# A change to a kernel

A Trainium2 kernel in raw Bass. Each change is traced through the code before it is run; then its result is given, and at the end why.

## The inputs

From the reference program:

~~~python
kernel_name = 'mk_metaformer_d4_conv_nchw256_r4_406051'
~~~

The reference program's inputs, by name, type and shape:

~~~text
x: float32 [8, 64, 16, 16]
L0_conv_Wq: float32 [64, 64]
L0_conv_bq: float32 [64]
L0_conv_Wk: float32 [64, 64]
L0_conv_bk: float32 [64]
L0_conv_Wv: float32 [128, 64]
L0_conv_bv: float32 [128]
L0_conv_Wf: float32 [64, 64]
L0_conv_bf: float32 [64]
L0_conv_bn_gamma: float32 [64]
L0_conv_bn_beta: float32 [64]
L0_conv_bn_mean: float32 [64]
L0_conv_bn_var: float32 [64]
L0_ffn_router_w: float32 [8, 64]
L0_ffn_w1: float32 [8, 64, 64]
L0_ffn_b1: float32 [8, 64]
L0_ffn_w2: float32 [8, 64, 64]
L0_ffn_b2: float32 [8, 64]
L1_conv_qkv_w: float32 [192, 64]
L1_conv_qkv_b: float32 [192]
L1_conv_fc_w: float32 [4, 4]
L1_conv_fc_b: float32 [4]
L1_conv_ln_g: float32 [16]
L1_conv_ln_b: float32 [16]
L1_conv_proj_w: float32 [64, 64]
L1_conv_proj_b: float32 [64]
L1_ffn_gate_w: float32 [64, 16]
L1_ffn_gate_b: float32 [16]
L1_ffn_w1: float32 [16, 64, 128]
L1_ffn_w2: float32 [16, 64, 128]
L1_ffn_w3: float32 [16, 128, 64]
L2_conv_phi_w: float32 [24, 256]
L2_conv_phi_b: float32 [24]
L2_conv_rms_w: float32 [256]
L2_conv_alpha_pre: float32 [1]
L2_conv_alpha_post: float32 [1]
L2_conv_alpha_res: float32 [1]
L2_conv_conv_w: float32 [64, 64, 3, 3]
L2_conv_conv_b: float32 [64]
L2_ffn_router_w: float32 [8, 64]
L2_ffn_w1: float32 [8, 64, 64]
L2_ffn_b1: float32 [8, 64]
L2_ffn_w2: float32 [8, 64, 64]
L2_ffn_b2: float32 [8, 64]
L3_conv_codebook: float32 [256, 64]
L3_ffn_gate_w: float32 [64, 8]
L3_ffn_gate_b: float32 [8]
L3_ffn_W1: float32 [8, 64, 128]
L3_ffn_b1: float32 [8, 128]
L3_ffn_W2: float32 [8, 128, 64]
L3_ffn_b2: float32 [8, 64]
~~~

## The kernel

This version passes the check below. Parts that the changes do not touch are left out, as marked.

~~~python
import concourse.bass as bass
from concourse import mybir
from contextlib import ExitStack
B, C, H, W = 8, 64, 16, 16
P = 128
NT = B * H * W // P
HALF = NT // 2
NPIX = H * W
DILS = (1, 2, 4, 8)
PADX = 8
CODES = 256
EPS_C, EPS_T = 1e-6, 1e-5
MOE = [dict(E=8, D2=64, act="gelu", skip=True, norm=True, swiglu=False),
       dict(E=16, D2=128, act="silu", skip=False, norm=True, swiglu=True),
       dict(E=8, D2=64, act="gelu", skip=True, norm=True, swiglu=False),
       dict(E=8, D2=128, act="gelu", skip=False, norm=False, swiglu=False)]
PACKS = {
    "x": [("xT", P, NT * C)],
    "c0": [("wqkv", P, 256), ("bqkv", P, 256), ("ident", P, P), ("headmask", P, 128),
           ("headmean", P, P), ("blockmask", P, 16), ("wf", P, 64), ("bf", P, 64), ("bng", P, 64), ("bnb", P, 64),
           ("bnm", P, 64), ("bnv", P, 64)],
    "c1": [("xR", P, NT * C)],
# ... lines 23 to 35 left out
STAGED = ("m0", "m1", "m2", "m3")
WSCALE = 64.0
CSCALE = 16.0
SPREAD = [0, 2]
DIRECT = [1, 3]
SPLIT = [("c0", "wqkv"), ("r", "rw0"), ("m0", "w1_0"), ("l1", "qkvw"), ("r", "rw1"), ("m1", "w1_1"),
         ("m1", "wu_1"), ("m1", "w2_1"), ("l2", "convw"), ("r", "rw2"), ("m2", "w1_2"), ("l2", "cbT"),
         ("r", "rw3"), ("m3", "w1_3"), ("m3", "w2_3")]
SPLIT_COLS = 512
PACK_OF = {name: pk for pk, name in SPLIT}
HIGHS = ["wqkv", "w1_1", "wu_1", "w2_1", "rw0", "w1_0", "qkvw", "rw1", "rw2", "w1_2", "rw3", "w1_3", "w2_3",
         "convw", "cbT"]
POOL_SCALED = ["wqkv", "w1_1", "wu_1"]
POOL_LOWS = POOL_SCALED + ["convw", "cbT"]
VEC_LOWS = [name for name in HIGHS if name not in POOL_LOWS]
HALF_PACK = [("identh", P, P), ("rowshift", P, 3 * P), ("sel0", 16, 4 * P), ("sel3", 16, 8 * P)]
def pack_columns(spec):
    at, where = 0, {}
    for name, rows, cols in spec:
        where[name] = (at, rows, cols)
        at += cols
    return where, at
def metaformer(nc: bass.Bass, dram, codebook, out):
    fp32, fp16, i32, u32 = mybir.dt.float32, mybir.dt.float16, mybir.dt.int32, mybir.dt.uint32
    ALU = mybir.AluOpType
    ACT = mybir.ActivationFunctionType
    AX = mybir.AxisListType.X
    ctx = ExitStack()
    with ctx:
        def sb(name, shape, dt=fp32):
            return ctx.enter_context(nc.sbuf_tensor(name, shape, dt))
        def sem(name):
            return ctx.enter_context(nc.semaphore(name))
        packs, K = {}, {}
        kvx_mem = sb("kvx_mem", [P, 3 * (NT + 2 * PADX) * 2 * C])
        staged_at = NT * 256
        for pk, spec in PACKS.items():
            where, width = pack_columns(spec)
            if pk in STAGED:
                packs[pk] = kvx_mem[:, staged_at:staged_at + width]
                staged_at += width
            else:
                packs[pk] = sb("pack_" + pk, [P, width])[:, :]
            for name, (at, rows, cols) in where.items():
# ... lines 80 to 84 left out
        WH, WL = {}, {}
        for _, name in SPLIT + [("", "mix"), ("", "projs")]:
            cols = K[name].shape[1] if name in K else 64
            WH[name] = sb(name + "_high", [P, cols], fp16)[:, :]
            WL[name] = sb(name + "_low", [P, cols], fp16)[:, :]
# ... lines 90 to 162 left out
        DEPTH = 8
        HIGH_LAG, LAG, PLAIN_LAG, TURNED_LAG = 2, 5, 3, 2
        ring = DEPTH * 512
        g = kvx_mem[:, 0:ring].rearrange("p (a c) -> p a c", a=DEPTH)
        gw = kvx_mem[:, ring:2 * ring].rearrange("p (a c) -> p a c", a=DEPTH)
        gh = kvx_mem[:, 2 * ring:5 * ring // 2].bitcast(fp16).rearrange("p (a c) -> p a c", a=DEPTH)
        gl = kvx_mem[:, 5 * ring // 2:3 * ring].bitcast(fp16).rearrange("p (a c) -> p a c", a=DEPTH)
        acc_out = big[:, 0:512].rearrange("p (a n) -> p a n", a=2)
        b2low = sb("b2low", [16, 65])
        b2both = sb("b2both", [16, 64], fp16)
        bank = [ctx.enter_context(nc.psum_tensor(f"bank{i}", [P, 512], fp32)) for i in range(8)]
        loaded = {pk: sem("loaded_" + pk) for pk in packs}
        S = {n: sem(n) for n in (
            "vec_step src_ready high_ready low_ready halves_T chan_act chan_vec weight_scaled weight_high weight_low_pool weight_low_vec "
            "consts_set qkv_out qkv_in sq_ready qk_normed q_T q_chan kv_out kv_sq "
            "norm_begun kvn_out heads_ready gate_out gmax_ready gexp_ready gated wf_in wf_out "
            "logits_out sub_ready exp_ready comb_ready comb_T comb_act comb_vec b2_ready "
            "h_out act_out cb_out weighted out_added routed b2_both acc_copied acc_T base_ready unit_high unit_low_vec unit_low_pool second_out acc_in "
            "logit_product logit_summed value_product tap_row_summed kv1_out kv1_in shift_out shift_in att_sub att_exp mix_set mix_out pb_out pbias_in "
            "cent_ready fsq_ready proj_out "
            "pads_set stack_T stack_act xsum_ready pool_out phis_ready poolT_in co_out cz_ready "
            "ce_ready post_ready bias_added conv_out conv_scaled conv_added cb_sq norm_out norm_set z_squared zz_ready dot_out nd_ready max_ready idx_ready gathered0 gathered1 gathered2 gathered3 stored").split()}
        block = ctx.enter_context(nc.Block())
        chunks = 4
        SPL = ["ln0", "ln1", "ln2", "stk", "fln", "ln3", "ln4", "ln5", "ln6", "ln7"]
        TRN = [x for x in SPL if x != "ln4"]
        units = [m["E"] * m["D2"] // P for m in MOE]
        first_unit = [chunks * sum(units[:m]) for m in range(4)]
        def spreads(m):
            return chunks * sum(units[a] for a in SPREAD if a < m)
        def added_before(m):
            return chunks * sum(units[a] for a in DIRECT if a < m)
        def low_on_pool(m, k):
            return MOE[m]["swiglu"] or k % 2 == 1
        def lows(m, k, pool):
            before = sum(low_on_pool(a, b) == pool for a in DIRECT if a < m for b in range(chunks * units[a]))
            return before + sum(low_on_pool(m, b) == pool for b in range(k + 1))
        AFTER_MOE = ("ln2", "ln4", "ln6")
        LOGIT_ORDER = [(r, i) for r in (1, 0, 2) for i in range(4)]
        SUMMED_BY_TENSOR = 0
        SHIFTS = [(i, r) for r in (0, 2) for i in range(4)]
        slots = [big[:, 768 * n:768 * n + 768] for n in range(6)] + \
                [pool_prod[:, 768 * n:768 * n + 768] for n in range(3)]
        logit_slots = [slots[4 + n % 4] for n in range(4)] + slots[0:4] + [slots[4 + n % 4] for n in range(4)]
        def taps(r, i, a, c0, c1):
            first = kvx[:, r, PADX - DILS[i]:PADX - DILS[i] + NT, a, c0:c1]
            (part, parts), (tile, tiles), (one, cols) = first.ap
            return bass.AP(first.tensor, first.offset,
                           [[part, parts], [DILS[i] * tile, 3], [tile, tiles], [one, cols]])
        @block.sync
        def _(sp):
            for pk in ("x", "r", "m1", "l2", "m3"):
                sp.dma_start(packs[pk], dram[pk]).then_inc(loaded[pk], 16)
            for c in range(chunks):
                sp.wait_ge(S["out_added"], added_before(3) + units[3] * (c + 1))
                t = slice(4 * c, 4 * c + 4)
                sp.dma_start(out[:, t, :], res[:, t, :]).then_inc(S["stored"], 16)
            sp.wait_ge(S["stored"], 16 * chunks)
        @block.gpsimd
        def _(pool):
            def scale_weights(names):
                for name in names:
                    pool.wait_ge(loaded[PACK_OF[name]], 16)
                    if name not in POOL_SCALED:
                        pool.wait_ge(S["weight_high"], HIGHS.index(name) + 1)
                    nc.gpsimd.tensor_scalar(K[name], K[name], WSCALE, 1.0, ALU.mult, ALU.mult)\
                        .then_inc(S["weight_scaled"], 1)
            def weight_lows(names):
                for name in names:
                    pool.wait_ge(S["weight_high"], HIGHS.index(name) + 1)
                    cols = K[name].shape[1]
                    pool.wait_ge(S["weight_scaled"], POOL_LOWS.index(name) + 1)
                    for at in range(0, cols, SPLIT_COLS):
                        part = slice(at, min(at + SPLIT_COLS, cols))
                        last = nc.gpsimd.tensor_tensor(WL[name][:, part], K[name][:, part], WH[name][:, part],
                                                       ALU.subtract)
                    last.then_inc(S["weight_low_pool"], 1)
            nc.gpsimd.memset(zrow[:, :], 0.0).then_inc(S["consts_set"], 1)
            nc.gpsimd.memset(probe[:, :], 0.0).then_inc(S["consts_set"], 1)
            nc.gpsimd.memset(minus[:, :], -WSCALE / 2).then_inc(S["consts_set"], 1)
            scale_weights(["wqkv"])
            weight_lows(["wqkv"])
            scale_weights(["w1_1", "wu_1"])
            weight_lows(["w1_1", "wu_1"])
            def with_skip(m):
                pool.wait_ge(S["src_ready"], chunks * (SPL.index(f"ln{2 * m + 1}") + 1))
                nc.gpsimd.tensor_tensor(base[:, :, :], res[:, :, :], xn[:, :, :], ALU.add).then_inc(S["base_ready"], 1)
            def unit_lows(m):
                for k in range(chunks * units[m]):
                    if low_on_pool(m, k):
                        n = first_unit[m] + k
                        pool.wait_ge(S["unit_high"], added_before(m) + k + 1)
                        nc.gpsimd.tensor_tensor(gl[:, n % DEPTH, :], gw[:, n % DEPTH, :], gh[:, n % DEPTH, :],
                                                ALU.subtract).then_inc(S["unit_low_pool"], 1)
            def plain_lows():
                pool.wait_ge(S["routed"], 1)
                for k in range(chunks * units[3]):
                    if low_on_pool(3, k):
                        n = first_unit[3] + k
                        pool.wait_ge(S["unit_high"], added_before(3) + k + 1)
                        nc.gpsimd.tensor_tensor(gl[:, n % DEPTH, :], g[:, n % DEPTH, :], gh[:, n % DEPTH, :],
                                                ALU.subtract).then_inc(S["unit_low_pool"], 1)
            with_skip(0)
            scale_weights(["convw", "cbT"])
            weight_lows(["convw", "cbT"])
            pool.wait_ge(S["second_out"], chunks * units[0])
            for x in (0, PADX + NT):
                nc.gpsimd.memset(kvx[:, :, x:x + PADX, :, :].rearrange("p r x a c -> p r (x a c)"), 0.0)\
                    .then_inc(S["pads_set"], 1)
            unit_lows(1)
            nc.gpsimd.tensor_tensor(cb2, K["cbT"], K["cbT"], ALU.mult).then_inc(S["cb_sq"], 1)
            pool.wait_ge(S["post_ready"], 1)
            nc.gpsimd.tensor_tensor(base[:, :, :], res[:, :, :],
                                    cbs[:, :].unsqueeze(1).broadcast_to([P, NT, C]), ALU.add)\
                .then_inc(S["bias_added"], 1)
            pool.wait_ge(S["bias_added"], 1)
            pool.wait_ge(S["conv_scaled"], 2)
            nc.gpsimd.tensor_tensor(base[:, :, :], base[:, :, :], fx[:, :, :], ALU.add).then_inc(S["conv_added"], 1)
            with_skip(2)
            for x in range(NT):
                pool.wait_ge(S["idx_ready"], x + 1)
                nc.gpsimd.indirect_dma_start(
                    out=zq[:, x, :], out_offset=None, in_=codebook,
                    in_offset=bass.IndirectOffsetOnAxis(ap=ix8[:, x, 0:1], axis=0))\
# ... lines 287 to 289 left out
        def _(act):
            for pk in ("c0", "half", "c1", "m0", "l1", "m2", "w2"):
                act.dma_start(packs[pk], dram[pk]).then_inc(loaded[pk], 16)
            def high(name, c, src=xn):
                act.wait_ge(S["src_ready"], chunks * SPL.index(name) + c + 1)
                nc.scalar.activation(xt[:, 4 * c:4 * c + 4, 0, :], src[:, 4 * c:4 * c + 4, :], ACT.Copy)\
                    .then_inc(S["high_ready"], 1)
            def split(name, between=None):
                src = {"stk": stk, "fln": fx}.get(name, xn)
                for c in range(2 if name in AFTER_MOE else 0, chunks):
                    high(name, c, src)
                if between:
                    between()
                if name in TRN:
                    act.wait_ge(S["halves_T"], 2 * TRN.index(name) + 1)
                    nc.scalar.activation(xs[:, 0:1024], bank[6][:, :].bitcast(fp16), ACT.Copy)\
                        .then_inc(S["chan_act"], 1)
            def copy_out(m, c):
                done = SPREAD.index(m) * chunks + c
                act.wait_ge(S["second_out"], first_unit[m] + units[m] * (c + 1))
                if done >= 2:
                    act.wait_ge(S["acc_T"], done - 1)
                nc.scalar.activation(acc_out[:, c % 2, :], bank[6 + c % 2][:, 0:256], ACT.Copy)\
                    .then_inc(S["acc_copied"], 1)
            def load_table(function):
                act.wait_ge(S["consts_set"], 2)
                nc.scalar.activation(probe[:, 1:2], probe[:, 0:1], function)
            def moe(m):
                cfg = MOE[m]
                E = cfg["E"]
                for h in range(2):
                    act.wait_ge(S["sub_ready"], 2 * m + h + 1)
                    t = slice(HALF * h, HALF * h + HALF)
                    nc.scalar.activation(rp[:, t, 0:E], rl[:, t, 0:E], ACT.Exp).then_inc(S["exp_ready"], 1)
                load_table(ACT.Silu if cfg["swiglu"] else ACT.Gelu)
                if m in SPREAD:
                    act.wait_ge(S["comb_T"], 2 * SPREAD.index(m) + 1)
                    nc.scalar.activation(cT[0:2 * E, 0:1024], bank[4][0:2 * E, :].bitcast(fp16), ACT.Copy)\
                        .then_inc(S["comb_act"], 1)
                N = chunks * units[m]
                if m == 3:
                    for k in range(N):
                        n = first_unit[m] + k
                        act.wait_ge(S["h_out"], n + 1)
                        if n >= DEPTH:
                            act.wait_ge(S["second_out"], n - DEPTH + 1)
                        for dst, done in ((g, "act_out"), (gh, "unit_high")):
                            nc.scalar.activation(dst[:, n % DEPTH, :], bank[k % 4][:, :], ACT.Gelu,
                                                 bias=K["b1_3"][:, k % units[m]:k % units[m] + 1],
                                                 scale=1 / WSCALE).then_inc(S[done], 1)
                    return
                if m in SPREAD:
                    for k in range(N):
                        n = first_unit[m] + k
                        act.wait_ge(S["h_out"], n + 1)
                        if n >= DEPTH:
                            act.wait_ge(S["second_out"], n - DEPTH + 1)
                        nc.scalar.activation(g[:, n % DEPTH, :], bank[k % 4][:, :], ACT.Gelu,
                                             bias=K[f"b1_{m}"][:, k % units[m]:k % units[m] + 1],
                                             scale=1 / WSCALE).then_inc(S["act_out"], 1)
                        if k >= 6 and (k - 6) % units[m] == 0:
                            copy_out(m, (k - 6) // units[m])
                    copy_out(m, chunks - 1)
                    high(f"ln{2 * m + 2}", 0)
                    high(f"ln{2 * m + 2}", 1)
                    return
                for k in range(N + LAG + 1):
                    n = first_unit[m] + k
                    if k == N + 3:
                        high(f"ln{2 * m + 2}", 0)
                        high(f"ln{2 * m + 2}", 1)
                    if k < N:
                        act.wait_ge(S["h_out"], n + 1)
                        if n >= DEPTH:
                            act.wait_ge(S["second_out"], n - DEPTH + 1)
                        nc.scalar.activation(g[:, n % DEPTH, :], bank[k % 2][:, :], ACT.Silu, scale=1 / WSCALE)\
                            .then_inc(S["act_out"], 1)
                    if HIGH_LAG <= k < N + HIGH_LAG:
                        n -= HIGH_LAG
                        act.wait_ge(S["weighted"], n + 1)
                        nc.scalar.activation(gh[:, n % DEPTH, :], gw[:, n % DEPTH, :], ACT.Copy)\
                            .then_inc(S["unit_high"], 1)
            def weight_high(name):
                if name in POOL_SCALED:
                    act.wait_ge(S["weight_scaled"], POOL_SCALED.index(name) + 1)
                else:
                    act.wait_ge(loaded[PACK_OF[name]], 16)
                nc.scalar.activation(WH[name], K[name], ACT.Copy, scale=1.0 if name in POOL_SCALED else WSCALE)\
                    .then_inc(S["weight_high"], 1)
            def square(n):
                act.wait_ge(S["qkv_in"], n + 1)
                nc.scalar.activation(big[:, 256 * n:256 * n + 256].rearrange("p (t c) -> p t c", c=P),
                                     qkv[:, 2 * n:2 * n + 2, 0:P], ACT.Square).then_inc(S["sq_ready"], 1)
# ... lines 383 to 443 left out
            def squares(h):
                nc.scalar.activation(fq[:, 8 * h:8 * h + 8, :], xn[:, 8 * h:8 * h + 8, :], ACT.Square)\
                    .then_inc(S["z_squared"], 1)
# ... lines 447 to 458 left out
        def _(dve):
            V = nc.vector
            steps = [0]
            def seq(ins):
                steps[0] += 1
                ins.then_inc(S["vec_step"], 1)
                dve.wait_ge(S["vec_step"], steps[0])
            def bc(ap, n):
                return ap.unsqueeze(len(ap.shape)).broadcast_to(list(ap.shape) + [n])
            def row(ap, n):
                return ap.unsqueeze(1).broadcast_to([ap.shape[0], n] + list(ap.shape[1:]))
            def rsqrt(dst, src, n):
                bits = seed[:, 0:n]
                seq(V.tensor_scalar(bits, src.bitcast(i32), 1, None, ALU.arith_shift_right))
                seq(V.tensor_scalar(dst.bitcast(i32), bits, -1.0, float(0x5F1FFFF9), ALU.mult, ALU.add))
                tmp, part = bits.bitcast(fp32), step_part[:, 0:n]
                seq(V.scalar_tensor_tensor(tmp, dst, -0.703952253, dst, ALU.mult, ALU.mult))
                seq(V.tensor_tensor(tmp, tmp, src, ALU.mult))
                seq(V.scalar_tensor_tensor(dst, tmp, 1.68191391, dst, ALU.add, ALU.mult))
                V.scalar_tensor_tensor(tmp, dst, -1.0, dst, ALU.mult, ALU.mult)
                seq(V.tensor_scalar_mul(part, dst, 3.0 / 8))
                seq(V.tensor_tensor(tmp, tmp, src, ALU.mult))
                seq(V.scalar_tensor_tensor(tmp, tmp, 10.0 / 3, tmp, ALU.add, ALU.mult))
                seq(V.scalar_tensor_tensor(dst, tmp, 5.0, part, ALU.add, ALU.mult))
            def low(name, c, src=xn):
                t = slice(4 * c, 4 * c + 4)
                dve.wait_ge(S["high_ready"], chunks * SPL.index(name) + c + 1)
                V.tensor_tensor(xt[:, t, 1, :], src[:, t, :], xt[:, t, 0, :], ALU.subtract)\
                    .then_inc(S["low_ready"], 1)
            def split(name):
                src = {"stk": stk, "fln": fx}.get(name, xn)
                for c in range(2 if name in AFTER_MOE else 0, chunks):
                    low(name, c, src)
                if name in TRN:
                    dve.wait_ge(S["halves_T"], 2 * TRN.index(name) + 2)
                    V.tensor_copy(xs[:, 1024:2048], bank[7][:, :].bitcast(fp16)).then_inc(S["chan_vec"], 1)
            def stats(src, x0, x1, eps, signal=False):
                for x in range(x0, x1):
                    last = V.bn_stats(bst[:, x, :], src[:, x, :])
                    if x == x0 and signal:
                        last.then_inc(S["norm_begun"], 1)
                seq(last)
# ... lines 501 to 508 left out
            def normed(src, x0, x1):
                seq(V.tensor_tensor(xn[:, x0:x1, :], src[:, x0:x1, :], bc(mean[:, x0:x1], C), ALU.subtract))
                for x in range(x0, x1, 4):
                    V.tensor_tensor(xn[:, x:x + 4, :], xn[:, x:x + 4, :], bc(rstd[:, x:x + 4], C), ALU.mult)\
                        .then_inc(S["src_ready"], 1)
            def code_distance(h):
                t = slice(8 * h, 8 * h + 8)
                dve.wait_ge(S["z_squared"], h + 1)
                seq(V.tensor_reduce(zz[:, t], fq[:, t, :], AX, ALU.add))
                V.tensor_scalar_mul(zz[:, t], zz[:, t], -1.0).then_inc(S["zz_ready"], 1)
            def ln(s, src, eps):
                x0 = 8 if f"ln{s}" in AFTER_MOE else 0
                stats(src, x0, NT, eps, signal=True)
                rsqrt(rstd[:, x0:NT], veps[:, x0:NT], NT - x0)
                normed(src, x0, NT)
                dve.wait_ge(S["src_ready"], chunks * SPL.index(f"ln{s}") + chunks)
                if s == 6:
                    code_distance(0)
                split(f"ln{s}")
            def alternate(ins):
                steps[0] += 1
                ins.then_inc(S["vec_step"], 1)
                dve.wait_ge(S["vec_step"], steps[0] - 1)
            def routing(m):
                cfg = MOE[m]
                E = cfg["E"]
                rank = row(K["rank8" if E == 8 else "rank16"], HALF)
                halves = (slice(0, HALF), slice(HALF, NT))
                A = [[a[:, t, 0:E] for a in (rl, rp, rk, o1, o2)] for t in halves]
                D = [[a[:, t] for a in rm] for t in halves]
                dve.wait_ge(S["logits_out"], m + 1)
                logits = bank[5][:, 0:NT * E].rearrange("p (t e) -> p t e", e=E)
                for (L, _, _, _, _), t in zip(A, halves):
                    if f"gb{m}" in K:
                        alternate(V.scalar_tensor_tensor(L, logits[:, t, :], 1 / WSCALE, row(K[f"gb{m}"], HALF),
                                                         ALU.mult, ALU.add))
                    else:
                        alternate(V.tensor_scalar_mul(L, logits[:, t, :], 1 / WSCALE))
                for (L, _, _, _, _), d in zip(A, D):
# ... lines 548 to 578 left out
                if cfg["norm"]:
                    for (_, Ex, _, _, _), d in zip(A, D):
                        alternate(V.tensor_reduce(d[5], Ex, AX, ALU.add))
                    if m != 1:
                        for d in D:
                            alternate(V.scalar_tensor_tensor(d[1], d[1], 1e-12, d[5], ALU.mult, ALU.max))
                total = 5 if m == 1 else 1
                for d in D:
                    alternate(V.reciprocal(d[2], d[total]))
                if m in DIRECT:
                    out_scale = 1 / (WSCALE * CSCALE) if cfg["swiglu"] else 1 / WSCALE
                    for (_, Ex, _, _, _), d in zip(A, D):
                        last = V.scalar_tensor_tensor(Ex, Ex, out_scale, bc(d[2], E), ALU.mult, ALU.mult)
                        if m == 3 and d is D[1]:
                            last.then_inc(S["routed"], 1)
                            dve.wait_ge(S["routed"], 1)
                        else:
                            alternate(last)
                    dve.wait_ge(S["vec_step"], steps[0])
                    return
                for (_, Ex, _, _, _), d in zip(A, D):
                    alternate(V.tensor_tensor(Ex, Ex, bc(d[2], E), ALU.mult))
# ... lines 601 to 612 left out
            def moe(m):
                cfg = MOE[m]
                routing(m)
                U = units[m]
                N = chunks * U
                if cfg["swiglu"]:
                    gated_units(m)
                    return
                if m == 3:
                    plain_units(m)
                    return
                turned_units(m)
            def turned_units(m):
                U, N = units[m], chunks * units[m]
                def residual(c):
                    done = SPREAD.index(m) * chunks + c
                    dve.wait_ge(S["acc_T"], done + 1)
                    if c == 0:
                        dve.wait_ge(S["base_ready"], m // 2 + 1)
                    t = slice(4 * c, 4 * c + 4)
                    V.scalar_tensor_tensor(res[:, t, :],
                                           bank[6 + c % 2][:, 256:512].rearrange("p (t c) -> p t c", c=C),
                                           1 / CSCALE, base[:, t, :], ALU.mult, ALU.add).then_inc(S["acc_in"], 1)
                for k in range(N):
                    n = first_unit[m] + k
                    dve.wait_ge(S["act_out"], n + 1)
                    dve.wait_ge(S["cb_out"], spreads(m) + k + 1)
                    V.tensor_tensor(gw[:, n % DEPTH, :], g[:, n % DEPTH, :], bank[4 + k % 2][:, :], ALU.mult)\
                        .then_inc(S["weighted"], 1)
                    if m == 0 and 3 <= k < 7:
                        constants[k - 3]()
                    if k in (8, 12):
# ... lines 645 to 655 left out
            def add_output(m, j):
                U = units[m]
                c, e = j // U, j % U
                dve.wait_ge(S["second_out"], first_unit[m] + j + 1)
                if j >= 1:
                    dve.wait_ge(S["out_added"], added_before(m) + j)
                for t in range(4):
                    x = 4 * c + t
                    last = V.scalar_tensor_tensor(res[:, x, :], bank[4 + j % 4][:, 64 * t:64 * t + 64],
                                                  rp[:, x, e:e + 1], res[:, x, :], ALU.mult, ALU.add)
                last.then_inc(S["out_added"], 1)
            def gated_units(m):
                U, N, n0 = units[m], chunks * units[m], first_unit[m]
                for k in range(N + LAG + 1):
                    if k < N:
                        dve.wait_ge(S["act_out"], n0 + k + 1)
                        V.scalar_tensor_tensor(gw[:, (n0 + k) % DEPTH, :], g[:, (n0 + k) % DEPTH, :], CSCALE / WSCALE,
                                               bank[2 + k % 2][:, :], ALU.mult, ALU.mult).then_inc(S["weighted"], 1)
                    j = k - LAG
                    if 0 <= j < N:
                        add_output(m, j)
                    if k == LAG + 2 * U + 1:
                        dve.wait_ge(S["out_added"], added_before(m) + 2 * U + 2)
                        stats(res, 0, 8, EPS_C)
                    if k == N:
                        rsqrt(rstd[:, 0:8], veps[:, 0:8], 8)
                        normed(res, 0, 8)
                    if k == N + LAG:
                        low(f"ln{2 * m + 2}", 0)
                        low(f"ln{2 * m + 2}", 1)
                dve.wait_ge(S["out_added"], added_before(m) + N)
            def plain_units(m):
                N, n0 = chunks * units[m], first_unit[m]
                for k in range(N + PLAIN_LAG):
                    if k < N and not low_on_pool(m, k):
                        n = n0 + k
                        dve.wait_ge(S["unit_high"], added_before(m) + k + 1)
                        V.tensor_tensor(gl[:, n % DEPTH, :], g[:, n % DEPTH, :], gh[:, n % DEPTH, :],
                                        ALU.subtract).then_inc(S["unit_low_vec"], 1)
                    if k >= PLAIN_LAG:
                        add_output(m, k - PLAIN_LAG)
            def mix_weights():
                dve.wait_ge(loaded["l1"], 16)
                seq(V.tensor_tensor(mix[:, :].rearrange("p (t c) -> p t c", c=16),
                                    K["fcmask"].rearrange("p (t c) -> p t c", c=16), bc(K["fcrep"], 16), ALU.mult))
                for h in range(2):
                    q = slice(64 * h, 64 * h + 64)
                    last = V.tensor_tensor(mix[q, :], mix[q, :], K["ident"][q, 64 * h:64 * h + 64], ALU.add)
                seq(last)
            def projection_weights():
                seq(V.tensor_scalar_mul(projs[:, :], K["projw"], K["lng"]))
                for name, a in (("mix", mix[:, :]), ("projs", projs[:, :])):
                    seq(V.tensor_scalar_mul(WH[name], a, WSCALE))
                    V.scalar_tensor_tensor(WL[name], a, WSCALE, WH[name], ALU.mult, ALU.subtract)\
                        .then_inc(S["mix_set"], 1)
            def last_bias():
                V.tensor_scalar_mul(b2both[:, :], K["b2_3"], WSCALE)
                V.tensor_scalar_add(b2low[:, 64:65], K["headmask"][0:16, 0:1], -1.0)
                seq(V.tensor_scalar_mul(b2low[:, 0:64], K["b2_3"], WSCALE))
                V.scalar_tensor_tensor(b2both[:, :], b2both[:, :], b2low[:, 64:65], b2low[:, 0:64], ALU.mult, ALU.add)\
                    .then_inc(S["b2_both"], 1)
            def phi_sums():
                dve.wait_ge(loaded["l2"], 16)
                seq(V.tensor_tensor(phig[:, :, :], K["phi"].rearrange("p (k n) -> p k n", n=4), row(K["rms"], 24),
                                    ALU.mult))
                V.tensor_reduce(phis[:, :], phig[:, :, :], AX, ALU.add).then_inc(S["phis_ready"], 1)
# ... lines 722 to 724 left out
            def weight_lows(names):
                for name in names:
                    dve.wait_ge(S["weight_high"], HIGHS.index(name) + 1)
                    V.scalar_tensor_tensor(WL[name], K[name], WSCALE, WH[name], ALU.mult, ALU.subtract)\
                        .then_inc(S["weight_low_vec"], 1)
# ... lines 730 to 744 left out
            rq = ms[:, :].rearrange("p (t a) -> p t a", a=2)
            for a, dst in ((1, qk[:, :, 1, :]), (0, q1[:, :, :])):
                for t in (slice(0, HALF), slice(HALF, NT)):
                    V.tensor_tensor(dst[:, t, :], qk[:, t, a, :], bc(rq[:, t, a], 64), ALU.mult)\
                        .then_inc(S["qk_normed"], 1)
            seq(V.tensor_scalar_add(small[:, :], K["bnv"], 1e-5))
# ... lines 751 to 819 left out
            for n, (r, i) in enumerate(LOGIT_ORDER):
# ... lines 821 to 826 left out
                if r == SUMMED_BY_TENSOR:
                    last.then_inc(S["logit_product"], 1)
                else:
                    seq(last)
                    seq(V.tensor_reduce(bank[r][:, 96 * i:96 * i + 96], product.rearrange("p (g c) -> p g c", c=8), AX,
# ... lines 832 to 848 left out
            def outputs_in(i):
                dve.wait_ge(S["tap_row_summed"], 3 * i + 3)
                V.tensor_tensor(s3[:, i, :, :, :],
                                bank[2 + i][:, 0:256].rearrange("p (x h c) -> p x h c", h=2, c=8),
                                bc(total[:, i, :, :], 8), ALU.mult)
            for i in range(4):
                for r in range(3):
                    if i == 0:
                        dve.wait_ge(S["att_exp"], r + 1)
                    m = 3 * i + r
                    product = slots[m % 6] if i < 3 else slots[6 + r]
                    if 6 <= m < 9:
                        dve.wait_ge(S["tap_row_summed"], m - 5)
# ... lines 862 to 870 left out
                if i == 0:
                    seq(V.tensor_reduce(ls[:, :].rearrange("p (i g) -> p i g", i=4),
                                        le[:, :, :, :].rearrange("p i t g -> p i g t"), AX, ALU.add))
                    seq(V.reciprocal(ls[:, :], ls[:, :]))
                else:
                    outputs_in(i - 1)
            seq(V.tensor_reduce(stk[:, :, 48:64], pool_prod[:, :].rearrange("p (t x c) -> p x c t", t=9, c=16), AX,
# ... lines 878 to 936 left out
            M = hx[:, 8:24].rearrange("p (a b) -> p a b", b=4)
            MT = hx[:, 8:24].rearrange("p (a b) -> p b a", b=4)
            for step in range(40):
                v = M if step % 2 == 0 else MT
                total = V.tensor_reduce(rs4[:, :], v, AX, ALU.add)
                if step == 0:
# ... lines 943 to 985 left out
        def _(pe):
            T = nc.tensor
            ident = K["ident"]
            def transposed(name):
                for j in range(2):
                    if name in AFTER_MOE:
                        pe.wait_ge(S["acc_in"], chunks * SPREAD.index(AFTER_MOE.index(name)) + 3 + j)
                    for x in range(8):
                        if x % 4 == 0:
                            pe.wait_ge(S["low_ready"], chunks * SPL.index(name) + 2 * j + x // 4 + 1)
                        mm = T.transpose(bank[6 + j][:, :].bitcast(fp16)[:, P * x:P * x + P],
                                         xt[:, 8 * j + x, :, :].rearrange("p a c -> p (a c)"), K["identh"])
                    mm.then_inc(S["halves_T"], 1)
            def chan_ready(name):
                pe.wait_ge(S["chan_act"], TRN.index(name) + 1)
                pe.wait_ge(S["chan_vec"], TRN.index(name) + 1)
            def project(dst, x, name):
                T.matmul(dst, xs[:, P * x:P * x + P], WH[name], start=True, stop=False)
                return T.matmul(dst, xs[:, P * x:P * x + P], WL[name], start=False, stop=True)
            def keep_warm(n, unused=7):
                for _ in range(n):
                    T.matmul(bank[unused][:, :], xs[:, 0:P], xs[:, 0:512], start=True, stop=True)
            def warm_for_norm(s, n):
                pe.wait_ge(S["norm_begun"], s + 1)
                keep_warm(n, unused=2)
            def split_weights(name):
                if name in POOL_LOWS:
                    pe.wait_ge(S["weight_low_pool"], POOL_LOWS.index(name) + 1)
                else:
                    pe.wait_ge(S["weight_low_vec"], VEC_LOWS.index(name) + 1)
            def moe(m):
                cfg = MOE[m]
                E, U = cfg["E"], units[m]
                sel = K["sel3" if m == 3 else "sel0"]
                N = chunks * U
                n0 = first_unit[m]
                ahead = 0 if cfg["swiglu"] else 1
                early_units = 2 if cfg["swiglu"] else 4
                def first(k):
                    n, c, un = n0 + k, k // U, k % U
                    hb = 2 if cfg["swiglu"] else 4
                    if k >= hb:
                        if m == 3:
                            pe.wait_ge(S["unit_high"], added_before(3) + k - hb + 1)
                        else:
                            pe.wait_ge(S["act_out"], n - hb + 1)
                    if cfg["swiglu"] and k >= 2:
                        pe.wait_ge(S["weighted"], n - 1)
                    x = xs[:, 512 * c:512 * c + 512]
                    names = [(f"w1_{m}", bank[k % hb])] + ([("wu_1", bank[2 + k % 2])] if cfg["swiglu"] else [])
                    for name, dst in names:
                        T.matmul(dst[:, :], WH[name][:, P * un:P * un + P], x, start=True, stop=False)
                        mm = T.matmul(dst[:, :], WL[name][:, P * un:P * un + P], x, start=False, stop=True)
                    mm.then_inc(S["h_out"], 1)
                def spread(k):
                    n, c, un = n0 + k, k // U, k % U
                    if k >= 2:
                        pe.wait_ge(S["weighted"], n - 1)
                    T.matmul(bank[4 + k % 2][:, :], sel[:, P * un:P * un + P], cT[0:2 * E, 512 * c:512 * c + 512],
                             start=True, stop=True).then_inc(S["cb_out"], 1)
                def second(k):
                    n, c, un = n0 + k, k // U, k % U
                    out_bank = bank[4 + k % 4]
                    if k >= 4:
                        pe.wait_ge(S["out_added"], added_before(m) + k - 3)
                    if m == 3:
                        T.matmul(out_bank[:, 0:256], sel[:, P * un:P * un + P],
                                 b2both[:, :].unsqueeze(1).broadcast_to([16, 4, 64]),
                                 start=True, stop=False, skip_group_check=True)
                    pe.wait_ge(S["unit_high"], added_before(m) + k + 1)
                    for part, a in ((gh, 0), (gl, 1)):
                        if a == 1:
                            on_pool = low_on_pool(m, k)
                            pe.wait_ge(S["unit_low_pool" if on_pool else "unit_low_vec"], lows(m, k, on_pool))
                        for t in range(4):
                            for b, w in ((0, WH), (1, WL)):
                                mm = T.matmul(out_bank[:, 64 * t:64 * t + 64],
                                              part[:, n % DEPTH, P * t:P * t + P],
                                              w[f"w2_{m}"][:, 64 * un:64 * un + 64],
                                              start=(cfg["swiglu"] and t == 0 and a == 0 and b == 0),
                                              stop=(a == 1),
                                              skip_group_check=True)
                    mm.then_inc(S["second_out"], 1)
                def tile_pairs(ap):
                    return ap.rearrange("p (u h k) -> p h u k", h=2, k=P)
                def turned_second(k):
                    n, c, un = n0 + k, k // U, k % U
                    acc = bank[6 + c % 2]
                    if un == 0:
                        if SPREAD.index(m) * chunks + c >= 2:
                            pe.wait_ge(S["acc_in"], SPREAD.index(m) * chunks + c - 1)
                        for b in range(2):
                            for h in range(2):
                                T.matmul(acc[64 * h:64 * h + 64, 0:256], b2s[:, b, :],
                                         tile_pairs(cT[0:2 * E, 512 * c:512 * c + 512])[:, h],
                                         start=(b == 0), stop=False, skip_group_check=True)
                    pe.wait_ge(S["weighted"], n + 1)
                    for h in range(2):
                        mm = T.matmul(acc[64 * h:64 * h + 64, 0:256], K[f"w2_{m}"][:, 64 * un:64 * un + 64],
                                      tile_pairs(gw[:, n % DEPTH, :])[:, h], start=False, stop=(un == U - 1),
                                      skip_group_check=True)
                    mm.then_inc(S["second_out"], 1)
                def turn_back(c):
                    done = SPREAD.index(m) * chunks + c
                    pe.wait_ge(S["acc_copied"], done + 1)
                    for u in range(2):
                        mm = T.transpose(bank[6 + c % 2][:, 256 + P * u:256 + P * u + P],
                                         acc_out[:, c % 2, P * u:P * u + P], ident)
                    mm.then_inc(S["acc_T"], 1)
                chan_ready(f"ln{2 * m + 1}")
                if m in DIRECT:
                    split_weights(f"w2_{m}")
                else:
                    split_weights(f"w1_{m}")
                    pe.wait_ge(loaded["w2"], 16)
# ... lines 1101 to 1117 left out
                if m == 3:
                    pe.wait_ge(S["b2_both"], 1)
                    for k in range(N + PLAIN_LAG - 1):
                        if early_units <= k + ahead < N:
                            first(k + ahead)
                        if k >= PLAIN_LAG - 1:
                            second(k - PLAIN_LAG + 1)
                    return
                if m in SPREAD:
                    for k in range(N + TURNED_LAG):
# ... lines 1128 to 1132 left out
                        if j >= 0:
                            turned_second(j)
                            if j > U and j % U == 1:
                                turn_back(j // U - 1)
                    turn_back(chunks - 1)
                    return
                for k in range(N + LAG):
                    if early_units <= k + ahead < N:
# ... lines 1141 to 1156 left out
            for j in range(4):
                if j % 2 == 0:
                    pe.wait_ge(S["qk_normed"], j // 2 + 1)
                for e in range(2):
                    for h in range(2):
                        tt = 2 * (2 * j + e) + h
                        mm = T.matmul(bank[4][64 * h:64 * h + 64, P * j:P * j + P], qkv[:, tt, 64:128],
                                      qkv[:, tt, 128:256], start=(j == 0 and e == 0), stop=(j == 3 and e == 1),
                                      skip_group_check=True)
            mm.then_inc(S["kv_out"], 1)
# ... lines 1167 to 1226 left out
            for m in range(9):
                pe.wait_ge(S["value_product"], m + 1)
                for s in range(3):
                    mm = T.matmul(bank[2 + m // 3][:, 0:256], ident, slots[m % 6][:, 256 * s:256 * s + 256],
                                  start=(m % 3 == 0 and s == 0), stop=(m % 3 == 2 and s == 2))
                mm.then_inc(S["tap_row_summed"], 1)
            for name, weight, done in (("stk", "mix", "mix_out"), ("fln", "projs", "proj_out")):
                if name == "stk":
                    keep_warm(8, unused=5)
                else:
                    pe.wait_ge(S["fsq_ready"], 1)
                    keep_warm(12, unused=2)
                transposed(name)
                chan_ready(name)
                for x in range(NT):
                    mm = project(bank[x // 8][:, 64 * (x % 8):64 * (x % 8) + 64], x, weight)
                mm.then_inc(S[done], 1)
            warm_for_norm(3, 20)
            transposed("ln3")
# ... lines 1246 to 1269 left out
            for h in range(2):
                T.matmul(bank[h][:, :], zrow[:, 0:P], zrow[:, :], start=True, stop=False, skip_group_check=True)
            for x in range(NT):
                pe.wait_ge(S["stack_act"], x + 1)
                for x0, x1 in ((max(x - 1, 0), min(x + 2, 8)), (max(x - 1, 8), min(x + 2, NT))):
                    if x0 >= x1:
                        continue
                    dst = bank[x0 // 8][:, 64 * (x0 % 8):64 * (x0 % 8) + 64 * (x1 - x0)]
                    for r in range(3):
                        for w in (WH, WL):
                            taps = w["convw"][:, 192 * r + 64 * (x0 - x + 1):192 * r + 64 * (x1 - x + 1)]
                            mm = T.matmul(dst, stack[:, r, x, :], taps, start=False, stop=(x == NT - 1),
                                          skip_group_check=True)
                if x in (8, NT - 1):
# ... lines 1284 to 1292 left out
            for n in range(8):
                if n >= 4:
                    pe.wait_ge(S["nd_ready"], 2 * (n - 3))
                for x in (2 * n, 2 * n + 1):
                    dst = bank[n % 4][:, 256 * (x % 2):256 * (x % 2) + 256]
                    for a in range(2):
                        T.matmul(dst, minus[:, :], code_norm[:, a, :], start=(a == 0), stop=False)
                    for w in (WH, WL):
                        mm = T.matmul(dst, xs[:, P * x:P * x + P], w["cbT"], start=False, stop=(w is WL))
                mm.then_inc(S["dot_out"], 1)
            warm_for_norm(7, 16)
            transposed("ln7")
            moe(3)
def kernel(**inputs):
# ... lines 1307 to 1349 left out
    parts["lng"] = np.tile(v["L1_conv_ln_g"], 8)[:, None]
    parts["lnb"] = np.broadcast_to(np.tile(v["L1_conv_ln_b"], 8)[:, None], (P, P))
# ... lines 1352 to 1366 left out
    for name, E, per, size in (("sel0", 8, 2, 1.0), ("sel3", 8, 1, 1.0)):
        expert = np.arange(E // per * P) // (P // per)
        parts[name] = (np.tile(np.arange(E), 2)[:, None] == expert[None, :]) * size
    def pack(spec, dtype):
        where, width = pack_columns(spec)
        a = np.zeros((P, width), dtype)
        for name, (at, rows, cols) in where.items():
            a[0:rows, at:at + cols] = parts[name].astype(dtype) if dtype != np.float32 else parts[name]
        return a
    nc = bacc.Bacc("TRN2", target_bir_lowering=False, num_devices=1)
# ... lines 1377 to 1381 left out
    for name, a in arrays.items():
        dram[name[3:]] = nc.dram_tensor(name, a.shape, mybir.dt.from_np(a.dtype), kind="ExternalInput").ap()
    codebook = dram.pop("codebook")
    out = nc.dram_tensor("out_tokens", (P, NT, C), mybir.dt.float32, kind="ExternalOutput").ap()
# ... lines 1386 to 1390 left out
~~~

## The check

Each version is built for the chip and then run in the instruction-level simulator with its race detector on. The run must end, and the outputs must be finite and agree with the reference within bounds. A version can fail by a data race, a semaphore race, a deadlock, NaN or inf, wrong values, a read of memory that it has not written, or a refusal by the build. The simulator fills memory that was never written with NaN and refuses most reads of bytes that still belong to an earlier tile.

## Change 1, to the kernel above

~~~diff
--- before.py
+++ after.py
@@ -197,6 +197,11 @@
         def lows(m, k, pool):
             before = sum(low_on_pool(a, b) == pool for a in DIRECT if a < m for b in range(chunks * units[a]))
             return before + sum(low_on_pool(m, b) == pool for b in range(k + 1))
+        def high_on_vector(k):
+            return k % 4 == 2
+        def highs_by_scalar(k):
+            return highs_before_last + sum(not high_on_vector(a) for a in range(k + 1))
+        highs_before_last = added_before(3)
         AFTER_MOE = ("ln2", "ln4", "ln6")
         LOGIT_ORDER = [(r, i) for r in (1, 0, 2) for i in range(4)]
         SUMMED_BY_TENSOR = 0
@@ -259,7 +264,7 @@
                 for k in range(chunks * units[3]):
                     if low_on_pool(3, k):
                         n = first_unit[3] + k
-                        pool.wait_ge(S["unit_high"], added_before(3) + k + 1)
+                        pool.wait_ge(S["unit_high"], highs_by_scalar(k))
                         nc.gpsimd.tensor_tensor(gl[:, n % DEPTH, :], g[:, n % DEPTH, :], gh[:, n % DEPTH, :],
                                                 ALU.subtract).then_inc(S["unit_low_pool"], 1)
             with_skip(0)
@@ -333,7 +338,7 @@
                         act.wait_ge(S["h_out"], n + 1)
                         if n >= DEPTH:
                             act.wait_ge(S["second_out"], n - DEPTH + 1)
-                        for dst, done in ((g, "act_out"), (gh, "unit_high")):
+                        for dst, done in ((g, "act_out"), (gh, "unit_high"))[:1 if high_on_vector(k) else 2]:
                             nc.scalar.activation(dst[:, n % DEPTH, :], bank[k % 4][:, :], ACT.Gelu,
                                                  bias=K["b1_3"][:, k % units[m]:k % units[m] + 1],
                                                  scale=1 / WSCALE).then_inc(S[done], 1)
@@ -689,7 +694,11 @@
                 for k in range(N + PLAIN_LAG):
                     if k < N and not low_on_pool(m, k):
                         n = n0 + k
-                        dve.wait_ge(S["unit_high"], added_before(m) + k + 1)
+                        if high_on_vector(k):
+                            dve.wait_ge(S["act_out"], n + 1)
+                            seq(V.tensor_copy(gh[:, n % DEPTH, :], g[:, n % DEPTH, :]))
+                        else:
+                            dve.wait_ge(S["unit_high"], highs_by_scalar(k))
                         V.tensor_tensor(gl[:, n % DEPTH, :], g[:, n % DEPTH, :], gh[:, n % DEPTH, :],
                                         ALU.subtract).then_inc(S["unit_low_vec"], 1)
                     if k >= PLAIN_LAG:
@@ -1026,7 +1035,8 @@
                     hb = 2 if cfg["swiglu"] else 4
                     if k >= hb:
                         if m == 3:
-                            pe.wait_ge(S["unit_high"], added_before(3) + k - hb + 1)
+                            pe.wait_ge(S["act_out"], n - hb + 1)
+                            pe.wait_ge(S["unit_high"], highs_by_scalar(k - hb))
                         else:
                             pe.wait_ge(S["act_out"], n - hb + 1)
                     if cfg["swiglu"] and k >= 2:
@@ -1052,7 +1062,10 @@
                         T.matmul(out_bank[:, 0:256], sel[:, P * un:P * un + P],
                                  b2both[:, :].unsqueeze(1).broadcast_to([16, 4, 64]),
                                  start=True, stop=False, skip_group_check=True)
-                    pe.wait_ge(S["unit_high"], added_before(m) + k + 1)
+                    if m == 3 and high_on_vector(k):
+                        pe.wait_ge(S["unit_low_vec"], lows(m, k, False))
+                    else:
+                        pe.wait_ge(S["unit_high"], highs_by_scalar(k) if m == 3 else added_before(m) + k + 1)
                     for part, a in ((gh, 0), (gl, 1)):
                         if a == 1:
                             on_pool = low_on_pool(m, k)
~~~

### Trace

1. The hunks in order.
- H1 adds `high_on_vector(k)` (k % 4 == 2), `highs_by_scalar(k)` and `highs_before_last = added_before(3)`; plain Python.
- H2: Pool `plain_lows` waits `unit_high` for `highs_by_scalar(k)`.
- H3: ACT in m=3 writes only `g` (`act_out`) for k%4==2, and both `g` and `gh` otherwise.
- H4: the Vector engine, for k%4==2, waits `act_out`, copies `g` to `gh` under `seq`, then subtracts into `gl`. For k%4==0 it waits `unit_high` at the new count.
- H5: PE `first(k)` for m=3 waits `act_out` and `unit_high` before refilling `bank[k % 4]`.
- H6: PE `second(k)` waits `unit_low_vec` for vector-high units, and `unit_high` at the new count otherwise.

2. Constants for H1. units = 4, 16, 4, 8 and chunks = 4, so N for m=3 is 32. `first_unit[3]` = 4·(4+16+4) = 96. `added_before(3)` = 4·16 = 64. `highs_before_last` is assigned after the function that names it, but before any engine block calls it, so the closure resolves. The values for k = 0,1,2,3,4,5,6,7 are 65,66,66,67,68,69,69,70, and for k=31 it is 64+24 = 88.

3. What does `unit_high` really reach? In m=1 ACT increments it once per unit, 64 in all. In m=3 the slice `[:1 if high_on_vector(k) else 2]` parses as an upper bound of 1 or 2, so eight units (2,6,...,30) skip the `gh` activation. The total is 64+24 = 88, which equals the largest wait. The copy increments `vec_step`, not `unit_high`, so the only printed incrementer is still ACT. Each count names one event.

4. H2, Pool. It handles odd k only (`low_on_pool(3, k)` is k%2==1), and odd k is never k%4==2. For k=1 the wait is 66, the increment on `gh` of unit 1. For k=3 it is 67: units 0, 1, 3. For k=31 it is 88. The `g` write of the same unit comes before the `gh` write on ACT, and the Trainium skill's TensorE page gives ACT a strict FIFO queue; the unit's semaphore is on the later of the two. So both of Pool's sources are present.

5. H4, counts. `act_out` is incremented once per unit in every moe: 16+64+16 = 96 before m=3, hence n+1 for unit n. At k=2, n=98 and the wait is 99, met by the `g` activation of unit 2. For k=0 the wait is 65 and for k=4 it is 68, each that unit's own `gh`. For k=30, n=126 and the wait is 127. All are exact.

6. H4, read after write on one engine. The subtraction reads the `gh` just written by `tensor_copy`. The Trainium skill's VectorE page warns that the pipeline drain does not make this safe. Here the copy is inside `seq`, which does `ins.then_inc(S["vec_step"], 1)` and then `dve.wait_ge(S["vec_step"], steps[0])`. Is `steps[0]` level with the semaphore? Every printed increment of `vec_step` goes through `seq` or `alternate`, and each also bumps `steps[0]`. `routing(3)` ends with `dve.wait_ge(S["vec_step"], steps[0])`, so nothing is outstanding, and the `add_output` calls do not touch it. The copy has landed before the subtraction.

7. Could the copy overwrite a `gh` slot that PE still reads? Take k=10: n=106, slot 2, last used by n=98. ACT waits `second_out` ≥ 106-8+1 = 99 before writing `g` slot 2. `second(2)` has then finished its `gh` and `gl` matmuls. The Vector engine follows by `act_out` ≥ 107, which is downstream of that. At k=2, n=98, ACT waits `second_out` ≥ 91. The m=1 readers of `gh` ended long before, and m=2 uses only `g` and `gw`. The `gl` slot of the subtraction has the same chain.

8. The opposite direction: ACT rewrites `g` slot 2 at n=106 while the copy or subtraction for n=98 might still read it. ACT's wait needs `second(2)` complete, and `second(2)` waits `unit_low_vec` for unit 2, fired by the subtraction. The copy completed before that through `seq`. Slots mod 8 keep their class mod 4, so ACT never writes `gh` in slots 2 or 6 during m=3.

9. H5, banks 0-3. ACT reads `bank[k % 4]` once or twice. `first(4)`: n=100, `act_out` ≥ 97 and `unit_high` ≥ 65, both reads of unit 0. `first(6)`: n=102, `act_out` ≥ 99 is the single read of unit 2; `unit_high` ≥ 66 is already implied. `first(7)`: `act_out` ≥ 100 and `unit_high` ≥ 67 cover unit 3's second read. `first(31)`: k-4 = 27, `act_out` ≥ 124, `unit_high` ≥ 64+21 = 85: of 0..27, seven are vector units, so the 21st scalar one is 27. No write meets a read in the bank, which would be the PSUM collision.

10. H6. `lows(3, k, False)`: m=1 contributes 0 since swiglu puts all its lows on Pool, so the value is the number of even b ≤ k. For k=2 it is 2, for k=6 it is 4, for k=30 it is 16. Vector lows occur at every even k, in order: the second increment is unit 2's subtraction. PE's `gh` read is thus behind copy, `seq` wait, subtraction and increment. For k=1 the wait is `unit_high` ≥ 66, for k=31 it is 88. For m=1 the branch remains `added_before(1) + k + 1`.

11. Can the earlier wait on `unit_low_vec` deadlock? At PE step s it issues `first(s+1)` then `second(s-2)`. For even s-2, `second(s-2)` needs Vector iteration s-2. Vector calls before that reach `add_output(s-6)`, needing `second(s-6)`, issued by PE four steps earlier. `second(s-2)` also needs `out_added` for unit s-6, produced in Vector iteration s-3. ACT for unit s-2 needs `first(s-2)` and `second(s-10)`, both already issued. For s=4: `first(5)` needs unit 1's activations; `second(2)` needs iteration 2, which has no `add_output` before it. The last: `second(31)` at s=33 needs Pool's low of 31, unaffected. No cycle closes.

12. Values and legality. ACT formerly produced Gelu rounded to fp16; now the copy rounds the stored fp32 `g` to fp16, and `gl` takes `g - gh`, so the pair still sums to `g`. `gh` and `g` are [128, 512] SBUF slices starting at partition 0; a casting `tensor_copy` between SBUF operands is an ordinary Vector operation. No space is added.

13. Left out: the early `first` calls of PE (lines 1101 to 1117), parts of routing and Pool's call of `plain_lows`. Early calls have k < 4, so H5's branch does not apply to them.

14. Weighing: no fault was found in a count, an ordering or a cycle. The riskiest new access is the Vector write of `gh` slot n%8 against PE's reads from unit n-8. It is closed by ACT's `act.wait_ge(S["second_out"], n - DEPTH + 1)` followed by `dve.wait_ge(S["act_out"], n + 1)`. The forecast is that the version will pass.

Verdict before the run: it passes the check (chance of passing: 93 in 100).

### Result

The version passed the check.

## Why change 1 passed

A near version failed with a data race:

~~~text
RaceCondition: Single-core race (core 0)
READ(kvx_mem) without proper synchronization with prior op WRITE(kvx_mem) which is DVE instruction #1354, but this READ is only synchronized with DVE instructions through #1353.
Prior Instruction I-3601 : DVE TensorCopy wait:S[act_out]>=99 out=[dt.float16@kvx_mem_set+17408:[[24576, 128], [1, 512]]] in=[dt.float32@kvx_mem_set+1024:[[12288, 128], [1, 512]]]  update:S[vec_step]++1
[cut]
~~~

From that version to this one:

~~~diff
--- before.py
+++ after.py
@@ -1063,5 +1063,8 @@
                                  b2both[:, :].unsqueeze(1).broadcast_to([16, 4, 64]),
                                  start=True, stop=False, skip_group_check=True)
-                    pe.wait_ge(S["unit_high"], highs_by_scalar(k) if m == 3 else added_before(m) + k + 1)
+                    if m == 3 and high_on_vector(k):
+                        pe.wait_ge(S["unit_low_vec"], lows(m, k, False))
+                    else:
+                        pe.wait_ge(S["unit_high"], highs_by_scalar(k) if m == 3 else added_before(m) + k + 1)
                     for part, a in ((gh, 0), (gl, 1)):
                         if a == 1:
~~~

The weakest place is PE's first read of `gh` in `second(k)` for k % 4 == 2. ACT now skips that write. The Vector engine makes it with `seq(V.tensor_copy(gh...))`, which increments only `vec_step`, so `unit_high` no longer reports it: `highs_by_scalar(2)` is 66, the same count that unit 1 reaches.

The line that holds is `pe.wait_ge(S["unit_low_vec"], lows(m, k, False))`. For k=2 it waits for 2, the increment on unit 2's subtraction. `seq` makes the Vector engine wait for the copy before that subtraction, so the copy has landed when PE reads.

The near version used `unit_high` for every unit and waited for the low only at `a == 1`, after the `gh` matmuls had been issued. Its message names the copy with `wait:S[act_out]>=99`, which is unit 2 (n=98). Its output at fp16 offset 17408 is 16384 + 2·512, slot 2 of `gh`. The reader is not named; it is likely PE's `gh` matmul in `second(2)`, synchronized only through Vector instruction #1353, one before the copy at #1354.

The rule comes from the message and the code: a read on a different engine from the writer must wait on a count that only the real writer, or something ordered after it, can supply.

The trace in hindsight. The forecast was right. Step 10 decided it: the second Vector low is unit 2's, so PE's `gh` read lies behind copy, `seq` wait, subtraction and increment; step 6 supplies the `seq` part. Step 14 ranked the overwrite of a slot from unit n-8 as riskiest, while the near run broke on PE reading the new copy, which step 10 had closed. The pass settles, for the simulator, the deadlock question of step 11 and the left-out lines listed in step 13. It settles nothing about the chip.

To carry over. When a buffer's writer moves to another engine for some loop trips, recheck, for those trips, the waits ahead of the first read by each reader on a different engine from the new writer: one count among them must be reachable only after the new writer finishes, and a wait placed behind that read, before a later part of the same loop, is too late.
